# A change to a kernel

A Trainium2 kernel in raw Bass. Each change is traced through the code before it is run; then its result is given, and at the end why.

## The inputs

From the reference program:

~~~python
kernel_name = 'mk_adj_resnorm_d2_adj_r2_885b19'
~~~

The reference program's inputs, by name, type and shape:

~~~text
x: float32 [16, 512, 128]
adj: float32 [16, 512, 512]
L0_gnn_w_se: float32 [3, 128]
L0_gnn_b_se: float32 [3]
L0_gnn_conv1_w: float32 [128, 128, 1]
L0_gnn_bn1_g: float32 [128]
L0_gnn_bn1_b: float32 [128]
L0_gnn_bn1_m: float32 [128]
L0_gnn_bn1_v: float32 [128]
L0_gnn_conv2_w: float32 [128, 128, 17]
L0_gnn_bn2_g: float32 [128]
L0_gnn_bn2_b: float32 [128]
L0_gnn_bn2_m: float32 [128]
L0_gnn_bn2_v: float32 [128]
L0_gnn_w_msg: float32 [128, 128]
L0_gnn_b_msg: float32 [128]
L0_gnn_w_ih: float32 [384, 256]
L0_gnn_b_ih: float32 [384]
L0_gnn_w_hh: float32 [384, 128]
L0_gnn_b_hh: float32 [384]
L1_gnn_W1: float32 [5, 128, 256]
L1_gnn_b1: float32 [5, 256]
L1_gnn_W2: float32 [5, 256, 128]
L1_gnn_b2: float32 [5, 128]
L1_gnn_fusion_w: float32 [5]
~~~

## The kernel

This version passes the check below. Parts that the changes do not touch are left out, as marked.

~~~python
import itertools
import numpy as np
import concourse.bass as bass
from concourse import mybir
from contextlib import ExitStack
B, N, D = 16, 512, 128
TAPS = 17
PAD = (TAPS - 1) // 2
EPS = 1e-5
GROUPS = [list(range(25)), [0, 1, 2, 3, 4, 5, 6, 7, 8], [0, 9, 10, 11, 12, 13, 14],
          [6, 7, 8, 12, 13, 14], [3, 4, 5, 9, 10, 11]]
HID = 256
# ... lines 13 to 16 left out
PAIRS = B // 2
GSIZE = [2 * len(g) for g in GROUPS]
GOFF = [sum(GSIZE[:g]) for g in range(len(GROUPS))]
CC = sum(GSIZE)
NG = len(GROUPS)
CH = N // D
# ... lines 23 to 69 left out
    for side, rows in enumerate(dist_rows()):
# ... lines 71 to 76 left out
def gnn_kernel(nc, xT, adjT, consts, vecs, w_rows, b_rows, w_c1, w_c2, w_ih, w_hh, w_msg, b_msg,
# ... lines 78 to 84 left out
    with ctx:
        def sb(name, shape, dt=fp32):
            return ctx.enter_context(nc.sbuf_tensor(name, shape, dt))
        def sem(name):
            return ctx.enter_context(nc.semaphore(name))
# ... lines 90 to 107 left out
        gw2 = wraw[:].rearrange("p (g h o) -> p g h o", g=NG, h=2)
# ... lines 109 to 118 left out
        adj = sb("adj", [128, CH, N])
# ... lines 120 to 148 left out
        gw1 = flat2[:, 0:NG * HID].rearrange("p (g h) -> p g h", g=NG)
        x1 = sb("x1", [64, PAIRS, D])
        y_first = sb("y_first", [128, D]); base_first = sb("base_first", [128, 1]); rs_first = sb("rs_first", [128, 1])
        ac = sb("ac", [CC + NG, PAIRS, CC])
        dg = sb("dg", [CC, 4, PAIRS])
        dinv = sb("dinv", [CC, PAIRS])
        fw = sb("fw", [CC, NG]); fs = sb("fs", [CC, 4]); fe = sb("fe", [CC, NG]); wcol = sb("wcol", [CC, 1])
        gb1 = sb("gb1", [128, NG, 2])
        ring = [ctx.enter_context(nc.psum_tensor(f"ring{i}", [128, N], fp32)) for i in range(2)]
        p_outer = ctx.enter_context(nc.psum_tensor("p_outer", [128, N], fp32))
        p_middle = ctx.enter_context(nc.psum_tensor("p_middle", [128, N], fp32))
        p_r, p_z, p_gi, p_gh = [ctx.enter_context(nc.psum_tensor(n, [128, N], fp32)) for n in ("p_r", "p_z", "p_gi", "p_gh")]
        s_cst = sem("s_cst"); s_vec = sem("s_vec"); s_wc1d = sem("s_wc1d"); s_wrowd = sem("s_wrowd")
        s_brow = sem("s_brow"); s_wmsgd = sem("s_wmsgd"); s_bmsg = sem("s_bmsg"); s_w2d = [sem(f"s_w2d{i}") for i in range(3)]; s_wgd = sem("s_wgd")
        s_gd = sem("s_gd"); s_gw1d = sem("s_gw1d"); s_acd = sem("s_acd"); s_zero = sem("s_zero")
        s_prm = sem("s_prm"); s_shift = sem("s_shift"); s_f0 = sem("s_f0"); s_wsum = sem("s_wsum"); s_wtap = sem("s_wtap")
        s_w1s = sem("s_w1s"); s_whi = sem("s_whi"); s_wlo = sem("s_wlo"); s_w4l = sem("s_w4l"); s_wgs = sem("s_wgs")
        s_ac = sem("s_ac")
        s_deg = sem("s_deg"); s_dg = sem("s_dg"); s_dpow = sem("s_dpow"); s_dinv = sem("s_dinv")
        s_fw = sem("s_fw"); s_fe = sem("s_fe"); s_wcol = sem("s_wcol")
        s_x = [sem(f"s_x{p}") for p in range(4)]
        s_adj = [sem(f"s_adj{c}") for c in range(CH)]
        s_xh = sem("s_xh"); s_xl = sem("s_xl")
        s_rows = sem("s_rows"); s_rowb = sem("s_rowb"); s_ab = sem("s_ab"); s_val = sem("s_val"); s_valh = sem("s_valh")
        s_left = sem("s_left"); s_right = [sem(f"s_right{p}") for p in range(2)]
        s_c1 = sem("s_c1"); s_h1 = sem("s_h1"); s_steps = sem("s_steps"); s_f = sem("s_f")
        s_t12 = sem("s_t12"); s_t12h = sem("s_t12h"); s_t12l = sem("s_t12l"); s_t04 = sem("s_t04"); s_t04h = sem("s_t04h"); s_t04l = sem("s_t04l")
        s_t3h = sem("s_t3h"); s_t3l = sem("s_t3l")
        s_msg = sem("s_msg"); s_mt = sem("s_mt"); s_mh = sem("s_mh"); s_ml = sem("s_ml"); s_m0 = sem("s_m0")
        s_d = sem("s_d"); s_e = [sem(f"s_e{c}") for c in range(CH)]
        s_am = [sem(f"s_am{c}") for c in range(CH)]; s_amh = sem("s_amh"); s_aml = sem("s_aml")
        s_sum = [sem(f"s_stream{i}") for i in range(5)]; s_ev = sem("s_ev"); s_pq = sem("s_pq"); s_v = sem("s_v")
        s_cx = sem("s_cx"); s_w0 = sem("s_w0"); s_w2 = sem("s_w2"); s_ch = sem("s_ch"); s_cl = sem("s_cl")
        s_nmp = sem("s_nmp"); s_nh = sem("s_nh"); s_nl = sem("s_nl")
        s_gx = sem("s_gx"); s_gr = sem("s_gr"); s_gi = sem("s_gi"); s_gz = sem("s_gz")
        s_rt = sem("s_rt"); s_zt = sem("s_zt"); s_ghb = sem("s_ghb"); s_gg = sem("s_gg"); s_tt = sem("s_tt"); s_nn = sem("s_nn")
        s_ya = sem("s_ya"); s_yb = sem("s_yb"); s_y2 = sem("s_y2")
        s_t = sem("s_t"); s_yn = sem("s_yn"); s_st = sem("s_st"); s_mv = sem("s_mv"); s_scaled = sem("s_scaled"); s_base = sem("s_base"); s_rs = sem("s_rs"); s_nmr = sem("s_nmr"); s_nb = sem("s_nb"); s_grow = sem("s_grow"); s_yo = sem("s_yo")
        s_out = [sem(f"s_out{p}") for p in range(2)]
        s_spread = sem("s_spread"); s_columns = sem("s_columns"); s_combined = sem("s_combined"); s_msel = sem("s_msel")
        s_gathered = sem("s_gathered"); s_agT = sem("s_agT"); s_first = sem("s_first"); s_hid0 = sem("s_hid0"); s_hid1 = sem("s_hid1")
        s_second = sem("s_second"); s_sT = sem("s_sT"); s_back = sem("s_back"); s_ss = sem("s_ss"); s_agg2 = sem("s_agg2")
        s_o2 = sem("s_o2"); s_scattered = sem("s_scattered"); s_yfin = sem("s_yfin")
        s_fin = sem("s_fin")
        s_head_act = sem("s_head_act"); s_head_dve = sem("s_head_dve"); s_head_pool = sem("s_head_pool"); s_t0 = sem("s_t0")
# ... lines 194 to 197 left out
        LOTS = [(0, 4), (4, PAIRS - 1), (PAIRS - 1, PAIRS)]
        EARLY, LATE = (0, 1), (2,)
        def part(t, a, rows, width):
            flat = {2: lambda: t, 3: lambda: t.rearrange("p a b -> p (a b)"),
                    4: lambda: t.rearrange("p a b c -> p (a b c)")}[len(t.shape)]()
            return flat[0:rows, a:a + PAIRS * width].rearrange("p (j w) -> p j w", w=width)
        m0 = yn[:].rearrange("p c d -> p (c d)")
        diag = part(he[:], 0, CC, CC)
# ... lines 206 to 227 stand in the diff
            return LOTS[i][1] - LOTS[i][0]
        def pairs(h):
            return slice(HP * h, HP * h + HP)
        def group(g):
            return slice(GOFF[g], GOFF[g] + GSIZE[g])
# ... lines 233 to 240 stand in the diff
                pe.wait_ge(s_diag, 2)
                for h in range(2):
                    mm(BC_BANKS[h][0:CC, 0:HP * CC], cst[0:CC, C_SAME:C_SAME + CC], diag[:, pairs(h), :]).then_inc(s_spread, 1)
            def combine(self, pe, mm):
                for h in range(2):
                    pe.wait_ge(s_columns, h + 1)
                    mm(MSEL_BANKS[h][0:64, 0:HP * CC], cst[0:CC, C_SELT:C_SELT + 64], ac[0:CC, pairs(h), :]).then_inc(s_combined, 1)
            def aggregate(self, pe, mm, i):
# ... lines 249 to 288 stand in the diff
                    last = nc.tensor.transpose(TS_BANKS[i][0:CC, D * n:D * n + D], sT[:, j, :], cst[:, C_ID:C_ID + D])
# ... lines 290 to 296 stand in the diff
            def residual(self, pe, mm, i):
                mm(SC_BANKS[i][0:64, 0:D * lot_size(i)], cst[0:64, C_ID:C_ID + 64], x1[:, lot(i), :], True, False)
            def scatter(self, pe, mm, i):
                pe.wait_ge(s_o2, i + 1)
                first = i in EARLY
                mm(SC_BANKS[i][0:64, 0:D * lot_size(i)], cst[0:CC, C_SELT:C_SELT + 64], o2[:, lot(i), :], first, True).then_inc(s_scattered, 1)
        class GroupsAct:
            def degree_factors(self, act):
                act.wait_ge(s_dinv, 2); act.wait_ge(s_t3h, PAIRS); act.wait_ge(s_t3l, PAIRS)
                for j in range(PAIRS):
                    last = nc.scalar.activation(diag[:, j, :], cst[0:CC, C_ID:C_ID + CC], ACT.Identity, scale=dinv[:, j:j + 1])
                last.then_inc(s_diag, 1)
                for j in range(PAIRS):
                    last = nc.scalar.activation(ac[0:CC, j, :], ac[0:CC, j, :], ACT.Identity, scale=dinv[:, j:j + 1])
                last.then_inc(s_diag, 1)
            def combined(self, act):
                for h in range(2):
                    act.wait_ge(s_combined, h + 1)
                    nc.scalar.activation(msel[:, pairs(h), :], banked(MSEL_BANKS[h], 64, CC), ACT.Copy).then_inc(s_msel, 1)
            def channels(self, act, i):
# ... lines 317 to 340 stand in the diff
                nc.scalar.activation(o2[:, lot(i), :], banked(AGG2_BANKS[i], CC, D, lot_size(i)), ACT.Relu,
                                     scale=wcol[:, 0:1]).then_inc(s_o2, 1)
        def residual_sum(j):
            return SC_BANKS[2][0:64, 0:D] if j == PAIRS - 1 else yfin[:, j, :]
        def groups_power(pool, e):
            js = lot(e)
# ... lines 347 to 350 left out
        class GroupsDVE:
            def prepare(self, dve):
                TT, TS = nc.vector.tensor_tensor, nc.vector.tensor_scalar
                dve.wait_ge(s_fe, 1)
                nc.vector.tensor_tensor_reduce(out=fw[:], in0=fe[:], in1=cst[0:CC, C_G5:C_G5 + NG], scale=1.0, scalar=0.0,
                                               op0=ALU.mult, op1=ALU.add, accum_out=fs[:, 3:4]).then_inc(s_wcol, 1)
                nc.vector.reciprocal(fs[:, 0:1], fs[:, 2:3]).then_inc(s_wcol, 1)
                dve.wait_ge(s_wcol, 2)
                TT(wcol[:], fs[:, 3:4], fs[:, 0:1], ALU.mult).then_inc(s_wcol, 1)
            def columns(self, dve):
                for h in range(2):
# ... lines 362 to 377 stand in the diff
                    nc.vector.tensor_tensor(yfin[:, lot(i), :], banked(SC_BANKS[i], 64, D, lot_size(i)), x1[:, lot(i), :], ALU.add).then_inc(s_zz, 1)
                    dve.wait_ge(s_zz, i + 1)
                for j in range(*LOTS[i]):
                    last = nc.vector.bn_stats(gst[:, j, :], residual_sum(j))
                last.then_inc(s_gst, 1)
            def moments(self, dve, e):
                dve.wait_ge(s_gst, e + 1)
                for j in range(*LOTS[e]):
                    last = nc.vector.bn_aggr(gmv[:, j, :], gst[:, j, :])
                last.then_inc(s_gmv, 1)
            def normalise(self, dve, i):
                dve.wait_ge(s_gmv, i + 1); dve.wait_ge(s_grs, i + 1)
                for j in range(*LOTS[i]):
                    last = nc.vector.tensor_scalar(yfin[:, j, :], residual_sum(j), gmv[:, j, 0:1], grs[:, j:j + 1], ALU.subtract, ALU.mult)
                last.then_inc(s_yfin, 1)
        g_pe, g_act, g_dve = GroupsPE(), GroupsAct(), GroupsDVE()
# ... lines 394 to 433 left out
        def static(b, value):
            return isinstance(b, int) and b == value
# ... lines 436 to 441 left out
        def both(bank_, width):
            return bank_[:, 0:2 * NM].rearrange("p (b i) -> p b i", b=2)[:, :, 0:width]
        R_MSG, R_T, R_NMP = ring[1], ring[0], ring[1]
        D_ODD, D_EVEN = (p_outer, ring[0], ring[1], p_gh), (p_middle, p_outer, ring[0], ring[1])
        FIRST_MSG = p_z
        FIRST_D = (ring[0], ring[1], p_r, p_z)
        GATE = {"r": 0, "z": 1, "n": 2}
# ... lines 449 to 455 left out
        def _(sp):
            def load_adj(b, c):
                sp.dma_start(adj[:, c, :], adjT[b, D * c:D * c + D, :]).then_inc(s_adj[c], 16)
# ... lines 459 to 490 left out
            for c in range(CH):
                sp.wait_ge(s_am[c], 1)
                load_adj(1, c)
            sp.dma_start(fw[:], g_fw[:, :].to_broadcast([CC, NG])).then_inc(s_gd, 16)
            sp.dma_start(gb1[:], g_b1[:, :, :]).then_inc(s_gd, 16)
            sp.wait_ge(s_wgs, 2)
            sp.dma_start(gw2, g_w2.rearrange("g (h p) o -> p g h o", p=128)).then_inc(s_gd, 16)
            def step(b, v, n):
                if static(b, B - 1):
                    sp.wait_ge(s_cx, PAIRS)
                    sp.dma_start(gw1, g_w1.rearrange("g p h -> p g h")).then_inc(s_gw1d, 16)
# ... lines 502 to 517 left out
            for c in range(CH):
                sp.wait_ge(s_am[c], 2)
# ... lines 520 to 522 left out
            sp.dma_start(ac[CC:CC + NG, :, :], consts[0:NG, C_G5T:C_G5T + CC].unsqueeze(1).broadcast_to([NG, PAIRS, CC])).then_inc(s_bias, 16)
            sp.dma_start(ss[CC:CC + NG, :, :], g_b2.unsqueeze(1).broadcast_to([NG, PAIRS, D])).then_inc(s_bias, 16)
# ... lines 525 to 532 left out
        def _(pe):
            def mm(out_, w, x, start=True, stop=True):
                return nc.tensor.matmul(out_, w, x, start=start, stop=stop, skip_group_check=True)
# ... lines 536 to 539 left out
            def rows(v):
                for q in range(2):
                    last = mm(p_gh[64 * q:64 * q + 64, :], wrow[:], xin[:, (v + q) % 4, :])
                last.then_inc(s_rows, 1)
# ... lines 544 to 557 left out
            def stream(k, to, low, count, weights=0):
                w_h, w_l = (w0_h, w1_h, w2_h, w3_h, w4_h)[k], (w0_l, w1_l, w2_l, w3_l, w4_l)[k]
                at = (2, 0, 1, 4, 3)[k]
                groups = w_h.shape[1]
# ... lines 562 to 573 left out
            def stream_single(k, to):
                w, at = {0: (wc2[:, 0::3, :], 2), 4: (wc2[:, 2::3, :], 3)}[k]
                groups = w.shape[1]
# ... lines 577 to 579 left out
            def gate(out_, name, source, v_h, v_l, start, stop):
                cols = slice(D * GATE[name], D * GATE[name] + D)
                return mm3(out_[:], wg_h[:, source, cols], wg_l[:, source, cols], v_h, v_l, start, stop)
            def gate_high(out_, name, source, v_h, start):
                cols = slice(D * GATE[name], D * GATE[name] + D)
                mm(out_[:], wg_h[:, source, cols], v_h, start, False)
                mm(out_[:], wg_l[:, source, cols], v_h, False, False)
            def gate_low(out_, name, source, v_l, stop):
                cols = slice(D * GATE[name], D * GATE[name] + D)
# ... lines 589 to 598 left out
            def first():
                pe.wait_ge(s_wc1d, 16)
                for q in range(2):
                    pe.wait_ge(s_x[q], 16)
                    mm(ring[q][:], wc1[:], xin[:, q, :]).then_inc(s_c1, 1)
# ... lines 604 to 624 left out
                for c in range(CH):
                    pe.wait_ge(s_am[c], 1)
# ... lines 627 to 632 left out
                gate(p_gh, "n", 2, x_h[0][:], x_l[0][:], True, True).then_inc(s_gx, 1)
# ... lines 634 to 644 left out
                gate(p_r, "r", 0, c_h[:, 0, :], c_l[:, 0, :], False, True).then_inc(s_gr, 1)
                gate(p_gi, "n", 0, c_h[:, 0, :], c_l[:, 0, :], False, True).then_inc(s_gi, 1)
                gate(p_z, "z", 0, c_h[:, 0, :], c_l[:, 0, :], False, True).then_inc(s_gz, 1)
# ... lines 648 to 660 left out
            def even(b, v, n):
# ... lines 662 to 679 left out
                after(pe, s_ghb, n(0)); gate(p_gh, "n", 2, xb_h, xb_l, True, True).then_inc(s_gx, 1)
# ... lines 681 to 685 left out
                gate_low(p_r, "r", 1, n_l[:], False)
                gate(p_z, "z", 1, n_h[:], n_l[:], False, False)
                after(pe, s_tt, n(0)); gate(p_gi, "n", 1, n_h[:], n_l[:], True, False)
                after(pe, s_ch, n.pair(1)); after(pe, s_cl, n.pair(1))
                gate(p_r, "r", 0, cb_h, cb_l, False, True).then_inc(s_gr, 1)
                gate(p_gi, "n", 0, cb_h, cb_l, False, True).then_inc(s_gi, 1)
                gate(p_z, "z", 0, cb_h, cb_l, False, True).then_inc(s_gz, 1)
            def odd(b, v, n):
# ... lines 694 to 696 left out
                more = not static(b, B - 1)
                if static(b, B - 1):
                    pe.wait_ge(s_w0, PAIRS); pe.wait_ge(s_w2, PAIRS); pe.wait_ge(s_e[1], B)
                    g_pe.spread(pe, mm)
                if more:
                    for k in range(1, 3):
                        pe.wait_ge(s_x[(v + k) % 4], x_count(n, v, k))
                    after(pe, s_ghb, n(0))
                    rows(v + 1)
                    after(pe, s_xh, n(3)); after(pe, s_xl, n(3))
                    after(pe, s_w0, n.pair(0)); after(pe, s_pq, n.pair(0)); after(pe, s_e[0], n(1))
                    conv1(q, p_middle)
                    after(pe, s_w2, n.pair(0)); after(pe, s_e[1], n(1))
                    conv1(r, p_outer)
                    after(pe, s_e[3], n(1))
                    msg(q, R_MSG)
                after(pe, s_rt, n(0))
                gate(p_r, "r", 2, xb_h, xb_l, True, False)
                gate(p_r, "r", 0, cb_h, cb_l, False, False)
                after(pe, s_zt, n(0))
                gate(p_z, "z", 2, xb_h, xb_l, True, False)
                gate(p_z, "z", 0, cb_h, cb_l, False, False)
                after(pe, s_tt, n(0))
                gate(p_gi, "n", 0, cb_h, cb_l, True, False)
                if static(b, B - 1):
                    g_pe.combine(pe, mm)
                if more:
                    after(pe, s_val, n.pair(1))
                after(pe, s_ghb, n(0)); gate(p_gh, "n", 2, xb_h, xb_l, True, True).then_inc(s_gx, 1)
# ... lines 726 to 731 left out
                if static(b, B - 1):
                    pe.wait_ge(s_msel, 2)
                    pe.wait_ge(s_grow, B - 2)
                    for i in EARLY:
                        g_pe.aggregate(pe, mm, i)
                if more:
                    after(pe, s_t12h, n.pair(1))
                    after(pe, s_h1, n(3))
                    stream(1, p_outer, s_t12l, n.pair(1))
                    stream(2, p_middle, s_t12l, n.pair(1))
                after(pe, s_nh, n(1))
                gate_high(p_r, "r", 1, n_h[:], False)
                after(pe, s_nl, n(1))
                if more:
                    after(pe, s_left, n.pair(1)); after(pe, s_right[0], n.pair(1) * 96 - 80)
                    after(pe, s_ev, n.pair(1)); after(pe, s_yn, n(0)); after(pe, s_ghb, n(1))
                    dist(q, D_ODD)
                gate_low(p_r, "r", 1, n_l[:], True).then_inc(s_gr, 1)
                gate(p_gi, "n", 1, n_h[:], n_l[:], False, True).then_inc(s_gi, 1)
                gate(p_z, "z", 1, n_h[:], n_l[:], False, True).then_inc(s_gz, 1)
            def step(b, v, n):
                (odd if v % 2 else even)(b, v, n)
            first()
# ... lines 755 to 783 stand in the diff
            g_pe.scatter(pe, mm, 1)
            g_pe.scatter(pe, mm, 2)
        @block.scalar
        def _(act):
            A = nc.scalar.activation
            def x_high(v, n, k):
                after(act, s_x[(v + k) % 4], x_count(n, v, k)); after(act, s_gx, n(k - 3))
                A(x_h[(v + k) % 4][:], xin[:, (v + k) % 4, :], ACT.Copy).then_inc(s_xh, 1)
            def rows_factor(n, k):
                after(act, s_rows, n.pair(k + 1)); after(act, s_val, n.pair(k))
                A(ab, p_gh[:], ACT.Identity, bias=rowb[:, 0:1], scale=cst[:, C_ROW:C_ROW + 1]).then_inc(s_ab, 1)
            def rows_high(n, k):
                after(act, s_val, n.pair(k + 1)); after(act, s_left, n.pair(k))
                A(val_h[:], val, ACT.Copy).then_inc(s_valh, 1)
            def first_conv(n, k, slot, source):
                after(act, s_c1, n(k + 1)); after(act, s_f, n.pair(0))
                A(h1[:, slot, PAD:PAD + N], source[:], ACT.Relu, bias=prm[:, P_A1:P_A1 + 1],
                  scale=prm[:, P_S1:P_S1 + 1]).then_inc(s_h1, 1)
            def inner_high(n):
                after(act, s_t12, n.pair(1)); after(act, s_sum[1], n.pair(0)); after(act, s_sum[2], n.pair(0)); after(act, s_t12l, n.pair(0))
                A(t_h[:, 0:2], t_raw[:, 0:2], ACT.Copy).then_inc(s_t12h, 1)
            def outer_high(n):
                after(act, s_t04, n.pair(1)); after(act, s_sum[0], n.pair(0)); after(act, s_sum[4], n.pair(0)); after(act, s_t04l, n.pair(-1))
                A(t_h[:, 2:4], t_raw[:, 2:4], ACT.Copy).then_inc(s_t04h, 1)
            def middle_high(n):
                after(act, s_f, n.pair(1)); after(act, s_sum[3], n.pair(0)); after(act, s_t3l, n.pair(0))
                A(t_h[:, 4], phases(ef, 0)[:, 1], ACT.Copy).then_inc(s_t3h, 1)
            def first_sum(n, source, ev=ev):
                after(act, s_sum[1], n.pair(1)); after(act, s_pq, n.pair(0))
                A(ev, both(source, NM), ACT.Identity, bias=prm[:, P_A2:P_A2 + 1], scale=prm[:, P_NH:P_NH + 1]).then_inc(s_ev, 1)
            def msg_high(p, n, k):
                after(act, s_mt, n(k + 1)); after(act, s_nmp, n(k - 1))
                A(m_h[p][:], mt[:], ACT.Relu).then_inc(s_mh, 1)
# ... lines 817 to 819 left out
            def node_rows(n, k):
                after(act, s_t, n(k + 1)); after(act, s_yo, n(k)); after(act, s_grow, n(k))
                A(yn[:].rearrange("p c d -> p (c d)"), R_T[:], ACT.Copy).then_inc(s_yn, 1)
            def conv_out(n):
                after(act, s_cx, n.pair(1)); after(act, s_w0, n.pair(1)); after(act, s_w2, n.pair(1)); after(act, s_gz, n(0))
                A(c_h[:], cv[:, :, 0:N], ACT.Relu).then_inc(s_ch, 1)
            def neighbours(n):
                after(act, s_nmp, n(1)); after(act, s_gz, n(0))
                A(n_h[:], R_NMP[:], ACT.Copy).then_inc(s_nh, 1)
            def gate_n(n):
                after(act, s_gx, n(1)); after(act, s_tt, n(0))
                A(gg, p_gh[:], ACT.Identity, bias=prm[:, P_HB:P_HB + 1], scale=0.5).then_inc(s_ghb, 1)
            def gates(n):
                after(act, s_gr, n(1)); after(act, s_gg, n(0))
                A(rt, p_r[:], ACT.Tanh, bias=prm[:, P_RH:P_RH + 1], scale=0.5).then_inc(s_rt, 1)
                after(act, s_gz, n(1)); after(act, s_yb, n(0)); after(act, s_ya, n(0))
                A(zt, p_z[:], ACT.Tanh, bias=prm[:, P_ZH:P_ZH + 1], scale=0.5).then_inc(s_zt, 1)
            def candidate(n, k):
                after(act, s_tt, n(k + 1)); after(act, s_yb, n(k))
                A(nn, tt, ACT.Tanh, bias=vec[:, V_IN:V_IN + 1]).then_inc(s_nn, 1)
            def first():
# ... lines 841 to 855 left out
                A(ab, p_gh[:], ACT.Identity, bias=rowb[:, 0:1], scale=cst[:, C_ROW:C_ROW + 1]).then_inc(s_ab, 1)
                act.wait_ge(s_val, 1)
                A(val_h[:], val, ACT.Copy).then_inc(s_valh, 1)
                middle_high(o)
                act.wait_ge(s_mt, 1)
                A(m0, mt[:], ACT.Relu).then_inc(s_m0, 1)
                act.wait_ge(s_wsum, 2)
                A(w3_h[:], u3, ACT.Copy).then_inc(s_whi, 1)
# ... lines 864 to 867 left out
                A(w1_h[:], u1, ACT.Copy).then_inc(s_whi, 1)
                inner_high(o)
                act.wait_ge(s_wtap, 3)
                A(w2_h[:], u2, ACT.Copy).then_inc(s_whi, 1)
                act.wait_ge(s_wgd, 32)
                A(wg_h[:], wg, ACT.Copy).then_inc(s_wgs, 1)
                x_high(0, z, 2)
                x_high(0, z, 3)
                A(w0_h[:], wc2[:, 0::3, :], ACT.Copy).then_inc(s_whi, 1)
                act.wait_ge(s_mt, 2)
                A(m_h[1][:], mt[:], ACT.Relu).then_inc(s_mh, 1)
                act.wait_ge(s_prm, 6)
                first_sum(o, p_middle, ev0)
                A(w4_h[:], wc2[:, 2::3, :], ACT.Copy).then_inc(s_whi, 1)
# ... lines 882 to 888 left out
                A(fe[:], fw[:], ACT.Exp, bias=fs[:, 1:2], accum_out=fs[:, 2:3]).then_inc(s_fe, 1)
                gates(z)
            def normalise(q, n, k, pair=None, head=None):
                after(act, s_nb, n(k + 1)); after(act, s_rs, n(k + 1))
                act.wait_ge(s_out[q], dma_count(n, q, k))
                for c in range(CH):
                    rows_ = head if head is not None and c == 0 else yn[:, c, :]
                    last = A(yo[q][:, c, :], rows_, ACT.Identity, bias=nb[:, c:c + 1], scale=rs[:, c:c + 1])
                last.then_inc(s_yo, 1)
                if pair is not None:
                    node_share(q, n, k, pair)
            def node_share(q, n, k, pair):
                after(act, s_nb, n(k + 1)); after(act, s_rs, n(k + 1))
                A(x1[SLOT * q:SLOT * q + GN, pair, :], yn[0:GN, 0, :], ACT.Identity, bias=nb[0:GN, CH:CH + 1],
                  scale=rs[0:GN, CH:CH + 1]).then_inc(s_grow, 1)
# ... lines 904 to 908 left out
            def mask_high(n):
# ... lines 910 to 912 left out
                A(am_h[:], am[:], ACT.Copy).then_inc(s_amh, 1)
            def even(b, v, n):
# ... lines 915 to 921 left out
                if static(b, B - 2):
                    g_act.degree_factors(act)
# ... lines 924 to 929 left out
            def odd(b, v, n):
                more = not static(b, B - 1)
# ... lines 932 to 935 left out
                if more:
                    first_conv(n, 1, 0, p_middle)
                    first_conv(n, 2, 1, p_outer)
                    rows_high(n, 0)
                if not static(b, 1):
                    normalise(1, n, -2, pair_of(b, v, -2))
# ... lines 942 to 945 left out
                else:
                    g_act.combined(act)
# ... lines 948 to 951 left out
                if more:
                    gate_n(n)
                    middle_high(n)
                    first_sum(n, p_outer)
# ... lines 956 to 958 left out
                else:
                    act.wait_ge(s_ya, B - 1)
                    for i in EARLY:
                        g_act.channels(act, i)
                    node_share(0, n, -1, PAIRS - 1)
# ... lines 964 to 967 left out
            first()
# ... lines 969 to 978 left out
            A(rt[:, HEAD], p_r[:, HEAD], ACT.Tanh, bias=prm[:, P_RH:P_RH + 1], scale=0.5).then_inc(s_head_act, 1)
            A(rt[:, REST], p_r[:, REST], ACT.Tanh, bias=prm[:, P_RH:P_RH + 1], scale=0.5).then_inc(s_rt, 1)
            act.wait_ge(s_head_dve, V_TT); act.wait_ge(s_yb, B - 1)
            A(nn[:, HEAD], tt[:, HEAD], ACT.Tanh, bias=vec[:, V_IN:V_IN + 1]).then_inc(s_head_act, 1)
            act.wait_ge(s_gz, B); act.wait_ge(s_ya, B - 1)
            A(zt[:, HEAD], p_z[:, HEAD], ACT.Tanh, bias=prm[:, P_ZH:P_ZH + 1], scale=0.5).then_inc(s_head_act, 1)
            A(zt[:, REST], p_z[:, REST], ACT.Tanh, bias=prm[:, P_ZH:P_ZH + 1], scale=0.5).then_inc(s_zt, 1)
            g_act.hidden(act, 0)
            act.wait_ge(s_t0, 1)
            A(y_first[:], R_T[:, HEAD], ACT.Copy).then_inc(s_head_act, 1)
# ... lines 989 to 1014 stand in the diff
            TT, TS = nc.gpsimd.tensor_tensor, nc.gpsimd.tensor_scalar
            nc.gpsimd.memset(minus[:], -1.0)
            for tile, first, last in ((vscale, 1.0 + EPS, 1.0), (vshift, 4 * EPS * EPS, 4 * EPS)):
                nc.gpsimd.memset(tile[:, 0:CH], first)
                nc.gpsimd.memset(tile[:, CH:CH + 1], last)
            nc.gpsimd.memset(half[:], -0.5).then_inc(s_zero, 1)
# ... lines 1021 to 1023 left out
            nc.gpsimd.memset(ac[0:CC, :, :], 0.0).then_inc(s_zero, 1)
# ... lines 1025 to 1048 left out
            def powers(n, k):
# ... lines 1050 to 1056 left out
                after(pool, s_grow, n(k))
                TT(rs[:], base[:], cst[:, C_MH:C_MH + CH + 1], ALU.pow).then_inc(s_rs, 1)
                after(pool, s_mv, n(k + 1)); after(pool, s_rs, n(k + 1)); after(pool, s_nb, n(k))
                TT(nmr[:, 0:CH], mv[:, :, 0], rs[:, 0:CH], ALU.mult)
                TT(nmr[:, CH:CH + 1], mv[:, 0, 0:1], rs[:, CH:CH + 1], ALU.mult).then_inc(s_nmr, 1)
                after(pool, s_nmr, n(k + 1))
                TT(nb[:], nmr[:], minus[:], ALU.mult).then_inc(s_nb, 1)
            def step(b, v, n):
                if static(b, B - 2):
# ... lines 1066 to 1075 stand in the diff
                    TT(dg[:, 3, :], dg[:, 2, :], cst[0:CC, C_MH:C_MH + PAIRS], ALU.pow).then_inc(s_dpow, 1)
            batches(pool, step)
            pool.wait_ge(s_head_dve, V_MV)
            TS(base_first[:], mv[:, 0, 1:2], 1.0, 4 * EPS, ALU.mult, ALU.add).then_inc(s_head_pool, 1)
            pool.wait_ge(s_head_pool, G_BASE)
            TT(rs_first[:], base_first[:], cst[:, C_MH:C_MH + 1], ALU.pow).then_inc(s_head_pool, 1)
# ... lines 1082 to 1085 left out
        def _(dve):
# ... lines 1087 to 1090 left out
            def rows_val(n, k):
                after(dve, s_ab, n.pair(k + 1)); after(dve, s_valh, n.pair(k))
                STT(val, p_gh[:], brow[:, 0:1], ab, ALU.add, ALU.mult).then_inc(s_val, 1)
# ... lines 1094 to 1126 left out
            def mask(n, k, c):
# ... lines 1128 to 1130 left out
                TT(am[:, c, :], am[:, c, :], adj[:, c, :], ALU.mult).then_inc(s_am[c], 1)
            def gate_mid(n, k):
                after(dve, s_rt, n(k + 1)); after(dve, s_ghb, n(k + 1))
                STT(gg, rt, 1.0, gg, ALU.add, ALU.mult).then_inc(s_gg, 1)
                after(dve, s_gg, n(k + 1)); after(dve, s_gi, n(k + 1)); after(dve, s_nn, n(k))
                TT(tt, p_gi[:], gg, ALU.add).then_inc(s_tt, 1)
            def keep_share(v, n, k, spare=None, split=None):
                after(dve, s_zt, n(k + 1)); after(dve, s_y2, n(k))
# ... lines 1139 to 1152 left out
            def moments(n, k):
                for c in range(CH):
                    last = nc.vector.bn_aggr(mv[:, c, :], st[:, c, :])
                last.then_inc(s_mv, 1)
# ... lines 1157 to 1160 left out
            def second_sums(n):
# ... lines 1162 to 1164 left out
                STT(vv[:, 2], both(p_outer, NM), prm[:, P_N23:P_N23 + 1], pq[:, 0], ALU.mult, ALU.add).then_inc(s_v, 1)
# ... lines 1166 to 1170 left out
            def add_first(n):
                after(dve, s_sum[0], n.pair(1)); after(dve, s_cx, n.pair(1))
                STT(tiles(cv, 0), both(p_middle, TILE3), prm[:, P_H2:P_H2 + 1], tiles(cv, 0), ALU.mult, ALU.add).then_inc(s_w0, 1)
            def add_last(n):
                after(dve, s_sum[4], n.pair(1)); after(dve, s_cx, n.pair(1))
                STT(tiles(cv, 2), both(p_outer, TILE3), prm[:, P_S2:P_S2 + 1], tiles(cv, 2), ALU.mult, ALU.add).then_inc(s_w2, 1)
# ... lines 1177 to 1185 left out
            def first():
# ... lines 1187 to 1218 left out
                STT(tiles(cv, 0), both(p_outer, TILE3), prm[:, P_H2:P_H2 + 1], tiles(xpad[:, 0:2], 0), ALU.mult, ALU.add).then_inc(s_w0, 1)
# ... lines 1220 to 1227 left out
                STT(tiles(cv, 2), both(p_middle, TILE3), prm[:, P_S2:P_S2 + 1], tiles(xpad[:, 0:2], 2), ALU.mult, ALU.add).then_inc(s_w2, 1)
# ... lines 1229 to 1233 left out
                STT(tiles(cv, 2), both(p_outer, TILE3), prm[:, P_N23:P_N23 + 1], tiles(cv, 2), ALU.mult, ALU.add).then_inc(s_v, 1)
# ... lines 1235 to 1248 left out
                TT(ac[0:CC, :, :], ac[0:CC, :, :], cst[0:CC, C_ID:C_ID + CC].unsqueeze(1).broadcast_to([CC, PAIRS, CC]), ALU.add).then_inc(s_ac, 1)
                dve.wait_ge(s_sum[2], 1); dve.wait_ge(s_ev, 1)
                STT(pq0[:, 0], both(p_outer, NM), prm[:, P_N6:P_N6 + 1], ev0, ALU.mult, ALU.add)
                STT(pq0[:, 1], both(p_outer, NM), prm[:, P_P6:P_P6 + 1], ev0, ALU.mult, ALU.add).then_inc(s_pq, 1)
# ... lines 1253 to 1260 left out
                CP(dg[:, 0, :], p_gi[0:CC, 0:PAIRS]).then_inc(s_dg, 1)
# ... lines 1262 to 1277 left out
            def even(b, v, n):
# ... lines 1279 to 1292 left out
                moments(n, -1)
# ... lines 1294 to 1296 left out
            def odd(b, v, n):
                more = not static(b, B - 1)
# ... lines 1299 to 1303 left out
                if not more:
                    g_dve.columns(dve)
# ... lines 1306 to 1314 left out
                else:
                    g_dve.prepare(dve)
# ... lines 1317 to 1320 left out
                if not more:
                    moments(n, -1)
                neighbours_low(n)
                if more:
                    moments(n, -1)
                    middle_low(n)
                    outer_low(n)
                if more:
                    first_sums(n, p_middle)
# ... lines 1330 to 1333 left out
            first()
            batches(dve, step)
            dve.wait_ge(s_head_act, A_RT); dve.wait_ge(s_ghb, B)
            STT(gg[:, HEAD], rt[:, HEAD], 1.0, gg[:, HEAD], ALU.add, ALU.mult).then_inc(s_head_dve, 1)
            dve.wait_ge(s_head_dve, V_GG); dve.wait_ge(s_gi, B); dve.wait_ge(s_nn, B - 1)
            TT(tt[:, HEAD], p_gi[:, HEAD], gg[:, HEAD], ALU.add).then_inc(s_head_dve, 1)
            dve.wait_ge(s_rt, B)
            STT(gg[:, REST], rt[:, REST], 1.0, gg[:, REST], ALU.add, ALU.mult).then_inc(s_gg, 1)
            dve.wait_ge(s_gg, B)
            TT(tt[:, REST], p_gi[:, REST], gg[:, REST], ALU.add).then_inc(s_tt, 1)
# ... lines 1344 to 1348 left out
            TT(y2[:, HEAD], ya[:, HEAD], yb[:, HEAD], ALU.subtract).then_inc(s_head_dve, 1)
            g_dve.hidden(dve, 0)
            dve.wait_ge(s_head_act, A_YN); dve.wait_ge(s_mv, B - 1)
            nc.vector.bn_stats(st[:, 0, :], y_first[:]).then_inc(s_head_dve, 1)
            dve.wait_ge(s_head_dve, V_ST); dve.wait_ge(s_base, B - 1); dve.wait_ge(s_nmr, B - 1); dve.wait_ge(s_grow, B - 1)
            nc.vector.bn_aggr(mv[:, 0, :], st[:, 0, :]).then_inc(s_head_dve, 1)
# ... lines 1355 to 1361 stand in the diff
            dve.wait_ge(s_nn, B)
# ... lines 1363 to 1370 stand in the diff
            last.then_inc(s_st, 1)
            dve.wait_ge(s_st, B)
# ... lines 1373 to 1388 stand in the diff
    import concourse.bacc as bacc
    from concourse.bass_utils import run_bass_kernel_spmd
    a = lambda t: np.asarray(t)
    c = np.ascontiguousarray
    b_ih, b_hh = a(L0_gnn_b_ih).reshape(3, D), a(L0_gnn_b_hh).reshape(3, D)
    vecs = c(np.stack([a(L0_gnn_bn1_g), a(L0_gnn_bn1_b), a(L0_gnn_bn1_m), a(L0_gnn_bn1_v),
# ... lines 1395 to 1398 left out
    for side, rows in enumerate(dist_rows()):
        for r, (k, _, _, _) in enumerate(rows):
# ... lines 1401 to 1405 left out
    arrays = {
        "xT": c(a(x).transpose(0, 2, 1)), "adjT": c(a(adj).transpose(0, 2, 1)), "consts": constants(),
# ... lines 1408 to 1411 left out
        "g_w1": a(L1_gnn_W1), "g_b1": c(a(L1_gnn_b1).reshape(NG, 2, D).transpose(2, 0, 1)),
        "g_w2": a(L1_gnn_W2), "g_b2": a(L1_gnn_b2), "g_fw": a(L1_gnn_fusion_w).reshape(1, NG),
# ... lines 1414 to 1420 left out
~~~

## The check

Each version is built for the chip and then run in the instruction-level simulator with its race detector on. The run must end, and the outputs must be finite and agree with the reference within bounds. A version can fail by a data race, a semaphore race, a deadlock, NaN or inf, wrong values, a read of memory that it has not written, or a refusal by the build. The simulator fills memory that was never written with NaN and refuses most reads of bytes that still belong to an earlier tile.

## Change 1, to the kernel above

~~~diff
--- before.py
+++ after.py
@@ -206,22 +206,22 @@
         msel = part(he[:], PAIRS * CC, 64, CC)
         agT, hT0, hT1 = part(xpad[:], 0, 128, CC), part(flat2, NG * HID, 128, CC), part(he[:], 0, 128, CC)
         hT = (hT0, hT1)
-        hz = adj[:].rearrange("p a b -> p (a b)")[:, 0:2 * NG * CC].rearrange("p (k g c) -> p k g c", k=2, g=NG)
         sT = part(adj[:], 2 * NG * CC, 128, CC)
         ss, o2 = part(am[:], 0, CC + NG, D), part(am[:], PAIRS * D, CC, D)
         yfin = rows2[0:64, 0:PAIRS * D].rearrange("p (j d) -> p j d", d=D)
         gst = sb("gst", [64, PAIRS, 6]); gmv = sb("gmv", [64, PAIRS, 2]); gbase = sb("gbase", [64, PAIRS]); grs = sb("grs", [64, PAIRS])
-        s_bias = sem("s_bias"); s_zz = sem("s_zz"); s_diag = sem("s_diag"); s_hz = sem("s_hz")
+        s_bias = sem("s_bias"); s_zz = sem("s_zz"); s_diag = sem("s_diag"); s_ss1 = sem("s_ss1")
         s_gmv = sem("s_gmv"); s_gbase = sem("s_gbase"); s_grs = sem("s_grs"); s_gst = sem("s_gst")
         BC_BANKS = MSEL_BANKS = (p_outer, p_middle)
-        TR_BANKS = (p_outer, p_middle, ring[1])
-        W1_BANKS = (p_outer, p_middle, ring[1], p_gh, p_r, p_z)
-        W2_BANKS = (p_gi, p_r, p_z)
-        W1_LATE = (ring[0], p_middle)
-        W2_LATE = p_gi
-        TS_BANKS = (p_outer, p_middle)
-        AGG2_BANKS = (ring[1], p_gh, p_r)
+        TR_BANKS = (p_outer, p_middle, p_z)
+        W1_BANKS = ((p_outer, p_middle), (ring[1], p_gh), (ring[1], p_gh), (p_z, p_gi), (p_r, p_middle))
+        W2_BANKS = (p_gi, p_r, ring[1], p_z, p_r)
+        LATE_BANK = p_outer
+        TS_BANKS = (p_middle, p_gh, p_gi)
+        AGG2_BANKS = (ring[1], p_z, p_r)
         SC_BANKS = (p_outer, p_middle, ring[0])
+        AHEAD, JOINT = (0, 1), (2, 3, 4)
+        TURN = {0: 1, 1: 2, "late": 3, 2: 4, 3: 5, 4: 6}
         def lot(i):
             return slice(*LOTS[i])
         def lot_size(i):
@@ -233,8 +233,12 @@
         def banked(bank_, rows, width, count=HP):
             return bank_[0:rows, 0:count * width].rearrange("p (j w) -> p j w", w=width)
         def cols(bank_, g):
-            return bank_[:, 0:(PAIRS - 1) * GSIZE[g]].rearrange("p (j w) -> p j w", w=GSIZE[g])
-        ERL = slice(0, PAIRS - 1)
+            count = PAIRS - 1 if g in AHEAD else PAIRS
+            return bank_[:, 0:count * GSIZE[g]].rearrange("p (j w) -> p j w", w=GSIZE[g])
+        def of(g):
+            return slice(0, PAIRS - 1) if g in AHEAD else slice(0, PAIRS)
+        def late(k, g):
+            return LATE_BANK[:, D * k + GOFF[g]:D * k + GOFF[g] + GSIZE[g]]
         HEAD, REST = slice(0, D), slice(D, N)
         class GroupsPE:
             def spread(self, pe, mm):
@@ -249,40 +253,35 @@
                 for n, j in enumerate(range(*LOTS[i])):
                     last = mm(TR_BANKS[i][:, CC * n:CC * n + CC], x1[:, j, :], msel[:, j, :])
                 last.then_inc(s_gathered, 1)
-            def first_early(self, pe, mm, groups):
-                for g in groups:
+            def first(self, pe, mm, g):
+                if g == 1:
+                    pe.wait_ge(s_ghb, B)
+                if g == 2:
+                    pe.wait_ge(s_hid0, 2); pe.wait_ge(s_hid1, 2)
+                if g >= 3:
+                    pe.wait_ge(s_sT, g - 2)
+                for k in range(2):
+                    mm(cols(W1_BANKS[g][k], g), gw1[:, g, D * k:D * k + D], agT[:, of(g), group(g)]).then_inc(s_first, 1)
+            def first_late(self, pe, mm):
+                pe.wait_ge(s_agT, 3); pe.wait_ge(s_hid0, 1)
+                for k in range(2):
+                    for g in AHEAD:
+                        last = mm(late(k, g), gw1[:, g, D * k:D * k + D], agT[:, PAIRS - 1, group(g)])
+                last.then_inc(s_first, 1)
+            def second(self, pe, mm, g):
+                pe.wait_ge(s_hid0, TURN[g]); pe.wait_ge(s_hid1, TURN[g])
+                if g == 0:
+                    pe.wait_ge(s_tt, B)
+                if g == 1:
+                    pe.wait_ge(s_rt, B)
+                for k in range(2):
+                    last = mm(cols(W2_BANKS[g], g), gw2[:, g, k, :], hT[k][:, of(g), group(g)], k == 0, k == 1)
+                last.then_inc(s_second, 1)
+            def second_late(self, pe, mm):
+                pe.wait_ge(s_hid0, TURN["late"]); pe.wait_ge(s_hid1, TURN["late"])
+                for g in AHEAD:
                     for k in range(2):
-                        if g == 2:
-                            pe.wait_ge((s_rt, s_zt)[k], B)
-                        if g >= 3:
-                            pe.wait_ge((s_hid0, s_hid1)[k], g - 2)
-                        if (g, k) == (1, 1):
-                            pe.wait_ge(s_ghb, B)
-                        if (g, k) == (4, 0):
-                            pe.wait_ge(s_agT, 3)
-                        mm(cols(W1_BANKS[(2 * g + k) % 6], g), gw1[:, g, D * k:D * k + D],
-                           agT[:, ERL, group(g)]).then_inc(s_first, 1)
-            def second_early(self, pe, mm, groups):
-                for g in groups:
-                    pe.wait_ge(s_hid0, g + 1); pe.wait_ge(s_hid1, g + 1)
-                    if g in (1, 2):
-                        pe.wait_ge((s_hid0, s_hid1)[g - 1], 3)
-                    if g >= 3:
-                        pe.wait_ge(s_sT, g - 2)
-                    for k in range(2):
-                        last = mm(cols(W2_BANKS[g % 3], g), gw2[:, g, k, :], hT[k][:, ERL, group(g)], k == 0, k == 1)
-                    last.then_inc(s_second, 1)
-            def first_late(self, pe, mm):
-                pe.wait_ge(s_agT, 3)
-                for k in range(2):
-                    for g in range(NG):
-                        last = mm(W1_LATE[k][:, group(g)], gw1[:, g, D * k:D * k + D], agT[:, PAIRS - 1, group(g)])
-                    last.then_inc(s_first, 1)
-            def second_late(self, pe, mm):
-                for k in range(2):
-                    pe.wait_ge((s_hid0, s_hid1)[k], NG + 1)
-                    for g in range(NG):
-                        last = mm(W2_LATE[0:CC, 0:D], hz[:, k, g, :], gw2[:, g, k, :], g == 0 and k == 0, g == NG - 1 and k == 1)
+                        last = mm(late(0, g), gw2[:, g, k, :], hT[k][:, PAIRS - 1, group(g)], k == 0, k == 1)
                 last.then_inc(s_second, 1)
             def back(self, pe, mm, i):
                 for n, j in enumerate(range(*LOTS[i])):
@@ -290,7 +289,10 @@
                 last.then_inc(s_back, 1)
             def aggregate2(self, pe, mm, i):
                 pe.wait_ge(s_bias, 32)
-                pe.wait_ge(s_ss, i + 1)
+                if i == 1:
+                    pe.wait_ge(s_ss1, 1)
+                else:
+                    pe.wait_ge(s_ss, 1 + i // 2)
                 for n, j in enumerate(range(*LOTS[i])):
                     last = mm(AGG2_BANKS[i][0:CC, D * n:D * n + D], ac[:, j, :], ss[:, j, :])
                 last.then_inc(s_agg2, 1)
@@ -317,24 +319,24 @@
                 act.wait_ge(s_gathered, i + 1); act.wait_ge(s_x[0], 16 * (B // 4 + 1))
                 nc.scalar.activation(agT[:, lot(i), :], banked(TR_BANKS[i], 128, CC, lot_size(i)), ACT.Copy).then_inc(s_agT, 1)
             def hidden(self, act, g):
-                act.wait_ge(s_first, 2 * g + 1)
-                nc.scalar.activation(hT0[:, ERL, group(g)], cols(W1_BANKS[(2 * g) % 6], g), ACT.Relu,
+                act.wait_ge(s_first, 2 * g + 1 + (g in JOINT))
+                nc.scalar.activation(hT0[:, of(g), group(g)], cols(W1_BANKS[g][0], g), ACT.Relu,
                                      bias=gb1[:, g, 0:1]).then_inc(s_hid0, 1)
             def hidden_late(self, act):
-                act.wait_ge(s_hz, 1)
-                act.wait_ge(s_first, 2 * NG + 1)
-                for g in range(NG):
-                    last = nc.scalar.activation(hz[:, 0, g, group(g)], W1_LATE[0][:, group(g)], ACT.Relu, bias=gb1[:, g, 0:1])
+                act.wait_ge(s_first, 5)
+                for g in AHEAD:
+                    last = nc.scalar.activation(hT0[:, PAIRS - 1, group(g)], late(0, g), ACT.Relu, bias=gb1[:, g, 0:1])
                 last.then_inc(s_hid0, 1)
             def support(self, act, g):
-                act.wait_ge(s_second, g + 1)
-                nc.scalar.activation(sT[:, ERL, group(g)], cols(W2_BANKS[g % 3], g), ACT.Copy).then_inc(s_sT, 1)
-            def rows_early(self, act, i):
+                act.wait_ge(s_second, TURN[g])
+                nc.scalar.activation(sT[:, of(g), group(g)], cols(W2_BANKS[g], g), ACT.Copy).then_inc(s_sT, 1)
+            def support_late(self, act):
+                act.wait_ge(s_second, TURN["late"])
+                ahead = slice(0, GOFF[len(AHEAD)])
+                nc.scalar.activation(sT[:, PAIRS - 1, ahead], LATE_BANK[:, ahead], ACT.Copy).then_inc(s_sT, 1)
+            def rows(self, act, i):
                 act.wait_ge(s_back, i + 1)
                 nc.scalar.activation(ss[0:CC, lot(i), :], banked(TS_BANKS[i], CC, D, lot_size(i)), ACT.Copy).then_inc(s_ss, 1)
-            def rows_late(self, act):
-                act.wait_ge(s_second, NG + 1)
-                nc.scalar.activation(ss[0:CC, PAIRS - 1, :], W2_LATE[0:CC, 0:D], ACT.Copy).then_inc(s_ss, 1)
             def weigh(self, act, i):
                 act.wait_ge(s_wcol, 3)
                 act.wait_ge(s_agg2, i + 1)
@@ -362,16 +364,17 @@
                     dve.wait_ge(s_spread, h + 1)
                     nc.vector.tensor_tensor(ac[0:CC, pairs(h), :], ac[0:CC, pairs(h), :], banked(BC_BANKS[h], CC, CC), ALU.mult).then_inc(s_columns, 1)
             def hidden(self, dve, g):
-                dve.wait_ge(s_first, 2 * g + 2)
-                nc.vector.tensor_scalar(hT1[:, ERL, group(g)], cols(W1_BANKS[(2 * g + 1) % 6], g), gb1[:, g, 1:2], 0.0,
+                dve.wait_ge(s_first, 2 * g + 2 + (g in JOINT))
+                nc.vector.tensor_scalar(hT1[:, of(g), group(g)], cols(W1_BANKS[g][1], g), gb1[:, g, 1:2], 0.0,
                                         ALU.add, ALU.max).then_inc(s_hid1, 1)
             def hidden_late(self, dve):
-                dve.wait_ge(s_hz, 1)
-                dve.wait_ge(s_first, 2 * NG + 2)
-                for g in range(NG):
-                    last = nc.vector.tensor_scalar(hz[:, 1, g, group(g)], W1_LATE[1][:, group(g)], gb1[:, g, 1:2], 0.0,
-                                                   ALU.add, ALU.max)
+                dve.wait_ge(s_first, 5)
+                for g in AHEAD:
+                    last = nc.vector.tensor_scalar(hT1[:, PAIRS - 1, group(g)], late(1, g), gb1[:, g, 1:2], 0.0, ALU.add, ALU.max)
                 last.then_inc(s_hid1, 1)
+            def rows(self, dve, i):
+                dve.wait_ge(s_back, i + 1)
+                nc.vector.tensor_copy(ss[0:CC, lot(i), :], banked(TS_BANKS[i], CC, D, lot_size(i))).then_inc(s_ss1, 1)
             def sums(self, dve, i):
                 dve.wait_ge(s_scattered, i + 1)
                 if i in EARLY:
@@ -755,29 +758,31 @@
             batches(pe, step)
             pe.wait_ge(s_nl, B)
             pe.wait_ge(s_agT, 2); pe.wait_ge(s_gw1d, 16)
-            g_pe.first_early(pe, mm, range(1))
+            g_pe.first(pe, mm, 0)
             pe.wait_ge(s_head_dve, V_Y2); pe.wait_ge(s_yn, B - 1)
             nc.tensor.transpose(R_T[:, HEAD], y2[:, HEAD], cst[:, C_ID:C_ID + D]).then_inc(s_t0, 1)
-            g_pe.first_early(pe, mm, range(1, 3))
-            pe.wait_ge(s_tt, B)
-            g_pe.second_early(pe, mm, range(1))
-            pe.wait_ge(s_grow, B); pe.wait_ge(s_hid0, 2)
+            g_pe.first(pe, mm, 1)
+            g_pe.second(pe, mm, 0)
+            g_pe.second(pe, mm, 1)
+            pe.wait_ge(s_grow, B); pe.wait_ge(s_zt, B)
             g_pe.aggregate(pe, mm, 2)
-            g_pe.first_early(pe, mm, range(3, NG))
             pe.wait_ge(s_y2, B); pe.wait_ge(s_head_act, A_YN)
             for c in range(1, CH):
                 last = nc.tensor.transpose(R_T[:, D * c:D * c + D], y2[:, D * c:D * c + D], cst[:, C_ID:C_ID + D])
             last.then_inc(s_t, 1)
-            g_pe.second_early(pe, mm, range(1, 3))
-            pe.wait_ge(s_yn, B); pe.wait_ge(s_hid1, 4)
             g_pe.first_late(pe, mm)
-            g_pe.second_early(pe, mm, range(3, NG))
-            pe.wait_ge(s_sT, NG); pe.wait_ge(s_hid1, NG + 1)
-            for i in EARLY:
+            g_pe.first(pe, mm, 2)
+            g_pe.first(pe, mm, 3)
+            g_pe.first(pe, mm, 4)
+            g_pe.second_late(pe, mm)
+            for g in JOINT:
+                g_pe.second(pe, mm, g)
+            pe.wait_ge(s_yn, B)
+            g_pe.residual(pe, mm, 2)
+            pe.wait_ge(s_sT, NG + 1)
+            for i in range(3):
                 g_pe.back(pe, mm, i)
             g_pe.aggregate2(pe, mm, 0)
-            g_pe.second_late(pe, mm)
-            g_pe.residual(pe, mm, 2)
             g_pe.aggregate2(pe, mm, 1)
             g_pe.scatter(pe, mm, 0)
             g_pe.aggregate2(pe, mm, 2)
@@ -989,26 +994,24 @@
             act.wait_ge(s_tt, B)
             A(nn[:, REST], tt[:, REST], ACT.Tanh, bias=vec[:, V_IN:V_IN + 1]).then_inc(s_nn, 1)
             g_act.hidden(act, 1)
+            normalise(0, last, -2)
+            g_act.support(act, 0)
+            g_act.support(act, 1)
+            g_act.channels(act, 2)
+            g_act.hidden_late(act)
             g_act.hidden(act, 2)
-            g_act.channels(act, 2)
-            g_act.support(act, 0)
             g_act.hidden(act, 3)
             g_act.hidden(act, 4)
-            normalise(0, last, -2)
+            g_act.support_late(act)
             act.wait_ge(s_t, B); act.wait_ge(s_yo, B - 1); act.wait_ge(s_grow, B - 1)
             A(yn[:, 1:CH, :].rearrange("p c d -> p (c d)"), R_T[:, REST], ACT.Copy).then_inc(s_yn, 1)
-            g_act.support(act, 1)
-            g_act.support(act, 2)
-            g_act.hidden_late(act)
-            g_act.support(act, 3)
-            g_act.support(act, 4)
-            for i in EARLY:
-                g_act.rows_early(act, i)
-            g_act.weigh(act, 0)
+            for g in JOINT:
+                g_act.support(act, g)
+            g_act.rows(act, 0)
+            g_act.rows(act, 2)
+            for i in range(3):
+                g_act.weigh(act, i)
             normalise(1, last, -1, None, y_first[:])
-            g_act.rows_late(act)
-            g_act.weigh(act, 1)
-            g_act.weigh(act, 2)
             store_groups(act, 2, 1)
         @block.gpsimd
         def _(pool):
@@ -1066,10 +1069,6 @@
                     TS(dg[:, 0, :], dg[:, 1, :], -1.0, 1.0, ALU.mult, ALU.add).then_inc(s_dinv, 1)
                     pool.wait_ge(s_dinv, 1); pool.wait_ge(s_dpow, 1)
                     TT(dinv[:], dg[:, 3, :], dg[:, 0, :], ALU.mult).then_inc(s_dinv, 1)
-                if static(b, B - 1):
-                    for c in range(CH):
-                        pool.wait_ge(s_am[c], B)
-                    nc.gpsimd.memset(hz[:], 0.0).then_inc(s_hz, 1)
                 powers(n, -1)
                 if static(b, 1):
                     pool.wait_ge(s_dg, 3)
@@ -1355,7 +1354,6 @@
             dve.wait_ge(s_zt, B)
             STT(ya[:, REST], zt[:, REST], 3.0, xin[:, (B - 1) % 4, REST], ALU.add, ALU.mult).then_inc(s_ya, 1)
             g_dve.hidden(dve, 1)
-            g_dve.hidden(dve, 2)
             dve.wait_ge(s_head_dve, V_MV); dve.wait_ge(s_head_pool, G_RS)
             TS(x1[SLOT:SLOT + GN, PAIRS - 1, :], y_first[0:GN, :], mv[0:GN, 0, 0:1], rs_first[0:GN, :],
                ALU.subtract, ALU.mult).then_inc(s_grow, 1)
@@ -1363,8 +1361,9 @@
             STT(yb[:, REST], zt[:, REST], -1.0, nn[:, REST], ALU.add, ALU.mult).then_inc(s_yb, 1)
             dve.wait_ge(s_ya, B); dve.wait_ge(s_yb, B)
             TT(y2[:, REST], ya[:, REST], yb[:, REST], ALU.subtract).then_inc(s_y2, 1)
-            g_dve.hidden(dve, 3)
-            g_dve.hidden(dve, 4)
+            g_dve.hidden_late(dve)
+            for g in JOINT:
+                g_dve.hidden(dve, g)
             dve.wait_ge(s_yn, B)
             for c in range(1, CH):
                 last = nc.vector.bn_stats(st[:, c, :], yn[:, c, :])
@@ -1373,16 +1372,12 @@
             for c in range(1, CH):
                 last = nc.vector.bn_aggr(mv[:, c, :], st[:, c, :])
             last.then_inc(s_mv, 1)
-            g_dve.hidden_late(dve)
-            g_dve.sums(dve, 0)
-            g_dve.moments(dve, 0)
-            g_dve.sums(dve, 1)
-            g_dve.moments(dve, 1)
-            g_dve.normalise(dve, 0)
-            g_dve.sums(dve, 2)
-            g_dve.moments(dve, 2)
-            g_dve.normalise(dve, 1)
-            g_dve.normalise(dve, 2)
+            g_dve.rows(dve, 1)
+            for i in range(3):
+                g_dve.sums(dve, i)
+                g_dve.moments(dve, i)
+            for i in range(3):
+                g_dve.normalise(dve, i)
 def kernel(x, adj, L0_gnn_w_se, L0_gnn_b_se, L0_gnn_conv1_w, L0_gnn_bn1_g, L0_gnn_bn1_b, L0_gnn_bn1_m, L0_gnn_bn1_v,
            L0_gnn_conv2_w, L0_gnn_bn2_g, L0_gnn_bn2_b, L0_gnn_bn2_m, L0_gnn_bn2_v, L0_gnn_w_msg, L0_gnn_b_msg,
            L0_gnn_w_ih, L0_gnn_b_ih, L0_gnn_w_hh, L0_gnn_b_hh, L1_gnn_W1, L1_gnn_b1, L1_gnn_W2, L1_gnn_b2, L1_gnn_fusion_w):
~~~

### Trace

1. The hunks in order.
- Declarations: `hz` and `s_hz` go, `s_ss1` is new. `TR_BANKS[2]` becomes `p_z`; `W1_BANKS` becomes a pair per group; `W2_BANKS` has five entries; `LATE_BANK = p_outer`; `TS_BANKS` gains a third entry; `AGG2_BANKS[1]` becomes `p_z`; `AHEAD`, `JOINT`, `TURN` are new.
- `cols` covers 7 or 8 pairs by group; `of(g)` and `late(k, g)` are new.
- `GroupsPE`: `first`, `first_late`, `second`, `second_late` are rewritten, with new waits on `s_ghb`, `s_hid0`, `s_hid1`, `s_sT`, `s_agT`, `s_tt`, `s_rt`.
- `aggregate2` waits on `s_ss1` for lot 1, on `s_ss` otherwise.
- `GroupsAct`: `hidden`, `hidden_late`, `support`, `support_late`, `rows` use the new banks and counts.
- `GroupsDVE`: `hidden`, `hidden_late`, a new `rows` copy into `ss`.
- The tails of TensorE, ScalarE and VectorE are reordered.
- The GpSimd memset of `hz` goes, with its waits on `s_am[c]`.

2. Sizes. `GSIZE` = [50, 18, 14, 12, 12], `GOFF` = [0, 50, 68, 82, 94], `CC` = 106, `PAIRS` = 8. `cols` spans 350, 126, 112, 96 and 96 columns, all within 512. `late(0, 0)` is columns 0:50 of `p_outer`, `late(0, 1)` is 50:68, `late(1, 0)` is 128:178, `late(1, 1)` is 178:196. Both halves `k = 0` and `k = 1` lie in one tensor of shape `[128, N]` fp32, which is 512 values or one 2 KiB bank, on all 128 partitions.

3. Counts of `s_first`. TensorE order: `first(0)` gives 1, 2; `first(1)` gives 3, 4; `first_late` gives 5; `first(2)` 6, 7; `first(3)` 8, 9; `first(4)` 10, 11. ScalarE `hidden` waits `2 * g + 1 + (g in JOINT)` = 1, 3, 6, 8, 10, and VectorE waits 2, 4, 7, 9, 11. Both `hidden_late` wait for 5. The counts match.

4. Counts of `s_hid0`, `s_hid1`, `s_second`, `s_sT`. Both engines run hidden 0, 1, late, 2, 3, 4, giving 1 to 6 as in `TURN`. `s_second` comes from `second(0)`, `second(1)`, `second_late`, then 2, 3, 4: again 1 to 6. ScalarE runs `support(0)`, `support(1)`, `support_late`, then the joint three, so `s_sT` ends at 6 = `NG + 1`. `s_ss` gets 1 from `rows(act, 0)` and 2 from `rows(act, 2)`; `1 + i // 2` is 1 and 2. Only TensorE raises `s_first` and `s_second`, and each remaining semaphore has one producer.

5. Is there a cycle in the tail? `aggregate(2)` needs `s_grow` at `B`, from the VectorE `TS(x1[SLOT:...` line, which sits behind `hidden(dve, 1)` and needs only `first(1)`, issued earlier. `second(1)` needs `s_hid1 >= 2`, from the same `hidden(dve, 1)`. `channels(act, 2)` follows `support(act, 1)`, whose `s_second` 2 is issued before `aggregate(2)`. The transposes need `s_y2` at `B`, raised before `g_dve.hidden_late`. `first_late` needs `s_agT` 3 from `channels(act, 2)`. `first(3)` and `first(4)` need `s_sT` 1 and 2, given before. `second(4)` needs the last `hidden`, which needs `first(4)`. `pe.wait_ge(s_yn, B)` is met by the copy after `support_late`. The waits inside `normalise(0, last, -2)` and `normalise(1, ...)` hang on `s_nb` and `s_rs` from GpSimd and on `s_out[q]`; the definition of `after` and `last` is left out. Among the printed lines no cycle forms.

6. Reuse of banks by TensorE, one at a time.
- `first(1)` writes `ring[1]` and `p_gh` after `pe.wait_ge(s_nl, B)` and `s_ghb` at `B`.
- `second(0)` writes `p_gi` after `s_tt` at `B`; `second(1)` writes `p_r` after `s_rt` at `B`.
- `aggregate(2)` writes `p_z` after `s_zt` at `B`.
- `first_late` writes `p_outer`, last read by `hidden(act, 0)`: `pe.wait_ge(s_hid0, 1)`.
- `first(2)` rewrites `ring[1]`, `p_gh` after both `s_hid` at 2.
- `first(3)` writes `p_z`, read by `channels(act, 2)` (`s_agT` 3 already waited), and `p_gi`, read by `support(0)` (`s_sT` 1).
- `first(4)` writes `p_r` after `s_sT` 2, and `p_middle`, read by `hidden(dve, 0)`, covered by `s_hid1` 2.
- `second_late` rewrites `p_outer` 0:68 after both `s_hid` at 3. Each group's `k == 0` and `k == 1` run back to back, so the second `start` falls after the first group is finished.
- `second(2..4)` write `ring[1]`, `p_z`, `p_r` after `TURN[g]` on both engines.
- `back` writes `p_middle`, `p_gh`, `p_gi` after `s_sT` 6, and `s_hid1` 6 was waited in `second(4)`.
Every write here has its wait.

7. The two readers of `LATE_BANK`. ScalarE: `act.wait_ge(s_first, 5)` then `activation(hT0[:, PAIRS - 1, group(g)], late(0, g), ...)`, raising `s_hid0`. VectorE: `dve.wait_ge(s_first, 5)` then `tensor_scalar(hT1[:, PAIRS - 1, group(g)], late(1, g), ...)`, raising `s_hid1`. Before the change these reads came from `W1_LATE = (ring[0], p_middle)`, two banks. Does anything now keep them apart? ScalarE arrives from `channels(act, 2)`, VectorE from `TT(y2[:, REST], ...)`. VectorE's last waits on ScalarE are `s_nn` and `s_zt` at `B`, raised before `hidden(act, 1)`. ScalarE's last wait on VectorE in this stretch is `s_tt` at `B`, with `s_nb`/`s_rs` coming from GpSimd; none of these can follow VectorE's `hidden_late`, since `s_first` 5 itself needs `channels(act, 2)`, which ScalarE issues after them. Neither waits on `s_hid0` or `s_hid1` at 3. Both are released by the same increment. The Trainium skill, "PSUM — Partial Sum Buffer", states that two engines on one bank and quadrant at once raise a collision, ScalarE read against VectorE read included, and at disjoint columns too. Columns 0:68 and 128:196 of `p_outer` share the bank and all four quadrants. The reads are unordered: a PSUM bank conflict.

8. The removed memset carried `pool.wait_ge(s_am[c], B)`. `sT` lives in `adj`, so the VectorE `mask` reads of `adj` must end before `support(0)`. `support(0)` waits `s_second` 1, behind `s_hid1` 1 from `hidden(dve, 0)`, which VectorE runs after all batches. That chain orders it.

9. Who writes each read region? `hT0`/`hT1` pair 7 is written for groups 0 and 1 by `hidden_late`, for 2 to 4 by `hidden` over `slice(0, PAIRS)`. `sT[:, 7, 0:68]` comes from `support_late`, the rest from `support`. `agT` pair 7 comes from `channels(act, 2)` before `first_late`. `ss[0:CC]` is filled per lot by `rows`; lot 1 spans 3 × 128 columns of `p_gh`, read by VectorE alone. `scatter(0)` into `p_outer` follows `s_sT` 6. The VectorE copy from PSUM into fp32 SBUF is legal. No unwritten read appears.

10. Weighing. Shapes are legal, counts agree and no cycle shows, so the build should accept and the run should not hang. The unordered ScalarE and VectorE reads of `p_outer` in the two `hidden_late` functions lack an ordering edge on every schedule, and nothing found comes earlier. The forecast is a data race in the form of a PSUM bank conflict on `LATE_BANK`.

Verdict before the run: it fails with a data race (chance of passing: 14 in 100).

### Result

The version failed with a data race.

~~~text
PsumBankConflict: PSUM bank conflict (core 0): Activation READ(p_outer) and the earlier DVE READ(p_outer) both use PSUM bank 2, partitions 0-31, and nothing orders them: the earlier instruction is DVE instruction #529 and engine Activation is only synchronized with DVE instructions through #527.
Prior Instruction I-3294 : DVE TensorScalarPtr out=[dt.float32@he_set+792:[[2140, 128], [1, 18]]] in=[dt.float32@p_outer_set+178:[[512, 128], [1, 18]], dt.float32@gb1_set+3:[[10, 128], [1, 1]], 0] op0=AluOpType.add reverse0=False op1=AluOpType.max reverse1=False apply_transpose=False is_tensor_scalar_addr=False is_scalar_tensor_tensor=False is_tensor_tensor_scan=False negate_second_output=False  update:S[s_hid1]++1
Current Instruction I-2247 : ACT Activation wait:S[s_first]>=5 out=[dt.float32@wc2_set+2022:[[2176, 128], [1, 50]]] in=[dt.float32@p_outer_set:[[512, 128], [1, 50]], dt.float32@gb1_set:[[10, 128], [1, 1]], 1, 0] func=ActivationFunctionType.Relu 
~~~

## Trying a fix

Step 7 found this. The ACT read of 50 columns is `late(0, 0)`; the DVE read at 178, 18 wide, is `late(1, 1)`, instruction #529, beyond the #527 that Activation knows. VectorE's `hidden_late` should wait for ScalarE's, `s_hid0` at 3.

~~~diff
--- before.py
+++ after.py
@@ -369,5 +369,5 @@
                                         ALU.add, ALU.max).then_inc(s_hid1, 1)
             def hidden_late(self, dve):
-                dve.wait_ge(s_first, 5)
+                dve.wait_ge(s_first, 5); dve.wait_ge(s_hid0, TURN["late"])
                 for g in AHEAD:
                     last = nc.vector.tensor_scalar(hT1[:, PAIRS - 1, group(g)], late(1, g), gb1[:, g, 1:2], 0.0, ALU.add, ALU.max)
~~~

ScalarE raises `s_hid0` to 3 with its last `late(0, g)` read, so both VectorE reads follow both ScalarE reads. ScalarE reaches that point with no need of `s_hid1` at 3, so no cycle forms, and later increments come from ScalarE in order. The other printed readers in the tail use separate banks or are ordered through TensorE. What remains is a second fault in left-out lines or after this stopping point. Chance of passing: 88 in 100.

The patched version passed the check.

The run confirms that the added wait leaves no race or deadlock that the simulator reports; the patched version was not run on a chip. The patch cures the fault: VectorE's two late reads of `p_outer` now follow ScalarE's two. It gives up the overlap of the two `hidden_late` readers and holds VectorE's later work behind ScalarE's two late reads. The opposite order, `s_hid1` at 3 waited for in ScalarE's `hidden_late`, is another place to mend, and was not run.

## Why change 1 failed

The rule comes from the Trainium skill, "PSUM — Partial Sum Buffer": two engines on one bank and quadrant at once collide, even two reads at disjoint columns. Before the change `W1_LATE = (ring[0], p_middle)` gave each engine its own bank, so the two late readers needed no order between them. By the same page, a chip on which the reads overlap raises `PSUM_COLLISION` and mostly returns wrong data (not run).

The trace in hindsight. The forecast was right, and step 7 decided it. Two steps are loose without touching the verdict. Step 5 says the VectorE `TS(x1[SLOT:...` line needs only `first(1)`, but it also waits for `s_head_dve` at `V_MV` and `s_head_pool` at `G_RS`, which go back to the `R_T[:, HEAD]` transpose that TensorE issues before `first(1)`, so still no cycle forms. Step 1 calls the waits on `s_agT`, `s_ghb` and `s_rt` new, but the old functions already had waits on them. Steps 2 and 3 hold, and their spans and counts bear on the case. Step 5 rested on the left-out `after` and `last`, and step 7's list of ScalarE waits does too; step 6's `pe.wait_ge(s_nl, B)` for `ring[1]` rested on the left-out `neighbours_low`. The patched version keeps all these waits and the tail order and adds one wait, and the simulator found no cycle or race there. No second fault showed in the run.

To carry over. When a change packs outputs that ScalarE and VectorE evacuate separately into one PSUM tensor, check that a wait orders the two readers against each other, whichever increments release them; disjoint columns of one bank and quadrant do not keep them apart.
